# A change to a kernel

A Trainium2 kernel in raw Bass. Each change is traced through the code before it is run; then its result is given, and at the end why.

## The inputs

From the reference program:

~~~python
kernel_name = 'mk_flamingo_gated_d2_seqx_r4_1c288c'
~~~

The reference program's inputs, by name, type and shape:

~~~text
x: float32 [2, 512, 256]
ctx_768: float32 [2, 1024, 192]
mask_BxS2_bk0: bool [2, 1024]
g_xattn: float32 [2]
g_ffn: float32 [2]
L0_xattn_ln_x_g: float32 [192]
L0_xattn_ln_x_b: float32 [192]
L0_xattn_ln_l_g: float32 [256]
L0_xattn_ln_l_b: float32 [256]
L0_xattn_qn_g: float32 [64]
L0_xattn_kn_g: float32 [64]
L0_xattn_Wq: float32 [256, 256]
L0_xattn_Wkv: float32 [512, 192]
L0_xattn_Wlkv: float32 [512, 256]
L0_xattn_Wo: float32 [256, 256]
L0_xattn_bo: float32 [256]
L0_ffn_k0: bool [512, 1024]
L0_ffn_k1: bool [1024, 1024]
L0_ffn_k2: bool [1024, 256]
L0_ffn_s0: float32 []
L0_ffn_s1: float32 []
L0_ffn_s2: float32 []
L1_xattn_Wq: float32 [256, 1024]
L1_xattn_Wk: float32 [192, 1024]
L1_xattn_Wv: float32 [192, 1024]
L1_xattn_Wo: float32 [1024, 256]
L1_xattn_bo: float32 [256]
L1_ffn_gate_w: float32 [16, 256]
L1_ffn_gate_bias: float32 [16]
L1_ffn_w1: float32 [16, 192, 256]
L1_ffn_w2: float32 [16, 256, 192]
L1_ffn_w3: float32 [16, 192, 256]
L1_ffn_ws1: float32 [192, 256]
L1_ffn_ws2: float32 [256, 192]
L1_ffn_ws3: float32 [192, 256]
~~~

## The kernel

This version passes the check below. Parts that the changes do not touch are left out, as marked.

~~~python
from contextlib import ExitStack
import concourse.bass as bass
from concourse import mybir
from concourse.alu_op_type import AluOpType as ALU
F32 = mybir.dt.float32
F32R = mybir.dt.float32r
U8 = mybir.dt.uint8
U32 = mybir.dt.uint32
ACT = mybir.ActivationFunctionType
AX = mybir.AxisListType
P = 128
NB, S, D = 2, 512, 256
KT = D // P
TT = S // P
NCTX, DC = 1024, 192
DC1 = DC - P
CT = NCTX // P
DH = 64
NK0 = NCTX + S
NK1 = NCTX
HG = 4
NG1 = 1024 // DH // HG
UNITS = 16
BLOCKS = UNITS // 2
FF = 1024
MT = FF // P
# ... lines 27 to 29 left out
SCALE = DH ** -0.5
# ... lines 31 to 36 left out
CTX_BANKS = [3, 4, 2, 5]
# ... lines 38 to 44 left out
R_LN, R_W, R_XC = 0, 4096, 10240
R_AT = 2048
R_ATT0 = 14336
R_ATT1 = 18432
R_COLS = 40960
# ... lines 50 to 57 left out
def program(nc, stack, x_d, ctx_d, ctxT_d, mask_d, cst_d, bo_d, gbias_d, w0_d, k0_d, k1_d, k2_d, w1_d,
            gw_d, we_d, eye_d, ones_d, iota_d, out_d, comb_d):
    def sb(name, shape, dt=F32):
        return stack.enter_context(nc.sbuf_tensor(name, shape, dt))
    def sem(name):
        return stack.enter_context(nc.semaphore(name))
    R = sb("R", [P, R_COLS], F32R)
# ... lines 65 to 81 left out
    LNH0 = R[:, R_LN:R_LN + 1024].rearrange("p (k n) -> p k n", k=KT)
    LNL0 = R[:, R_LN + 1024:R_LN + 2048].rearrange("p (k n) -> p k n", k=KT)
    LNH = R[:, R_LN:R_LN + 2048].rearrange("p (k n) -> p k n", k=KT)
    LNL = R[:, R_LN + 2048:R_LN + 4096].rearrange("p (k n) -> p k n", k=KT)
    XC0 = [R[:, R_XC + 2048 * j:R_XC + 2048 * (j + 1)].rearrange("p (k n) -> p k n", k=2) for j in range(2)]
    XC1 = [R[:, R_XC + 4096 * j:R_XC + 4096 * (j + 1)].rearrange("p (k n) -> p k n", k=2) for j in range(2)]
    zero = R[:, 9728:9728 + P]
    pair1_keys = [FA[:, 2560:3072], FA[:, 3584:4096]]
    WH = R[:, R_W:R_W + W0_COLS]
    WL = R[:, R_W + W0_COLS:R_W + 2 * W0_COLS]
    xn = [FA[:, 1536 + D * t:1536 + D * (t + 1)] for t in range(TT)]
    late0 = [FA[:, 2048 + D * t:2048 + D * (t + 1)] for t in range(TT)]
    late1 = [FA[:, 2048:2304], FA[:, 2304:2560], FA[:, 3584:3840], FA[:, 3840:4096]]
    early = [wst[:, 1536:1792], wst[:, 1792:2048], xs[:, 0:256], xs[:, 256:512]]
    latent_aff = [[FA[:, 2560:3072], FA[:, 3072:3584]], [FA[:, 3584:4096], FA[:, 1024:1536]]]
    ctx_v = [buf[:, 0:CT * DC].rearrange("p (t n) -> p t n", t=CT) for buf in (FA, wst)]
    ctx_aff = [[FB[:, 1792 + 512 * kt:2304 + 512 * kt] for kt in range(2)],
               [FA[:, 1536 + 512 * kt:2048 + 512 * kt] for kt in range(2)]]
    PS = stack.enter_context(nc.psum_tensor("PS", [P, 8, 512], F32))
    class Attention:
        def __init__(self, layer):
            self.layer = layer
            nk = NK0 if layer == 0 else NK1
            self.nk, self.kt, self.ng, self.nb = nk, nk // P, nk // 512, nk // 512
            at = R_ATT0 if layer == 0 else R_ATT1
            def take(cols):
                nonlocal at
                at += cols
# ... lines 110 to 116 stand in the diff
                self.at = [[take(1024).rearrange("p (j n) -> p j n", j=2) for _ in range(2)]] * NB
            else:
                self.at = [[R[:, at_b + 1024 * j:at_b + 1024 * (j + 1)].rearrange("p (j n) -> p j n", j=2)
                            for j in range(2)] for at_b in (R_AT, R_XC)]
            self.probs = FA[:, 0:2 * nk].rearrange("p (r n) -> p r n", r=2)
            self.tmp = FA[:, 3072:3584].rearrange("p (r n) -> p r n", r=2)
            self.wo = (W0 if layer == 0 else W1)["wo"]
            self.score = [PS[:, 3 * r:3 * r + self.nb, :].rearrange("p b n -> p (b n)") for r in range(2)]
        def turn(self, u, g_):
            if g_ == 0:
                return PS[:, 6, :]
            return PS[:, 2, :] if self.layer == 1 else PS[:, 3 * (u % 2) + g_, :]
    L0, L1 = Attention(0), Attention(1)
    halves = [(slice(0, DH), slice(DH, P)), (slice(DH, P), slice(0, DH))]
    def key_block(i):
# ... lines 132 to 138 stand in the diff
    mask8 = FB[:, NK0:NK0 + 256].bitcast(U8)
    at32 = FB[:, 1792:2816].rearrange("p (j n) -> p j n", j=2)
    h1 = [R[:, 18432 + 8192 * j:18432 + 8192 * (j + 1)].rearrange("p (k n) -> p k n", k=MT) for j in range(2)]
    fw0 = R[:, 34816:36864].rearrange("p (k n) -> p k n", k=KT)
    fw1 = R[:, 36864:38912].rearrange("p (r k n) -> p r k n", r=2, k=MT)
    fh2 = R[:, 38912:40960].rearrange("p (r j n) -> p r j n", r=2, j=2)
    fw2 = R[:, 9216:9728].rearrange("p (r n) -> p r n", r=2)
    hf = FA[:, 0:1024].rearrange("p (r n) -> p r n", r=2)
    k0b = FA[:, 2560:3584].bitcast(U8).rearrange("p (k n) -> p k n", k=4)
    k12b = FB[:, 2048:2688].bitcast(U8).rearrange("p (r n) -> p r n", r=2)
    ew = [[R[:, R_W + 1536 * r + 768 * j:R_W + 1536 * r + 768 * (j + 1)] for j in range(2)] for r in range(2)]
    eh = R[:, 18432:20480].rearrange("p (r j n) -> p r j n", r=2, j=2)
    gw = [R[:, 9856 + 32 * j:9888 + 32 * j].rearrange("p (k n) -> p k n", k=KT) for j in range(2)]
    est = wst[:, 0:1536].rearrange("p (r n) -> p r n", r=2)
    silu = FA[:, 0:1024].rearrange("p (r n) -> p r n", r=2)
    hcomb = FA[:, 1024:2048].rearrange("p (r n) -> p r n", r=2)
    hful = FA[:, 2560:3584].rearrange("p (r n) -> p r n", r=2)
    comb = FB[:, 0:2048].rearrange("p (r n) -> p r n", r=2)
    gst = wst[:, 1536:1568]
    RT = FB[:, 2048:2816]
    comb_rows = [xs[0:E, :], FA[0:E, 3584:4096]]
    names = (
        "x_in0 x_in1 ctx_in mask_in cst_in bo_in w0_in0 w0_in1 w1_in k0_in k1_in0 k1_in1 ctxT_in0 ctxT_in1 gw_in we_in0 we_in1 comb_in0 comb_in1 "
        "comb_out stores zeroed gates bo_gated bo_added w0_split maskbias_ready "
        "ln_var ln_std ln_xn ln_turned ln_aff ln_hi ln_lo cx_var cx_std cx_xn cx_turned cx_aff cx_hi cx_lo "
        "qk0_done qk0_raw qk0_sq qk0_ss qk0_norm qk0_rr qk0_spread qk0_rb qk0_scaled qk0_hi qk0_lo qk0_lo_pool v0_done v0_hi v0_lo "
        "scored_context scored maxed expd turned p_hi p_lo pv_done o_tmp o_sum rsum rspread rbc at_norm at_hi at_lo wo_done x_att "
# ... lines 166 to 172 stand in the diff
            eng.wait_ge(s[name], value)
    class Steps:
        def __init__(self, eng, name):
            self.eng, self.sem, self.base, self.n = eng, s[name], 0, 0
        def __call__(self, ins):
            self.n += 1
            ins.then_inc(self.sem, 1)
        def wait(self):
            self.eng.wait_ge(self.sem, self.base + self.n)
    mm = nc.tensor.matmul
    eye_ap = eye[:, :]
    def three(pairs):
        out = []
        for (ah, al), (bh, bl) in pairs:
            out += [(ah, bh), (al, bh), (ah, bl)]
        return out
    def group(out, passes, skip=False):
        for n, (a, b) in enumerate(passes):
            last = mm(out, a, b, start=(n == 0), stop=(n == len(passes) - 1), skip_group_check=skip)
        return last
    def wcol(layer, name, kt, width, a, b):
        off = (W0 if layer == 0 else W1)[name] + kt * width
        return off + a, off + b
    def wpair(layer, name, kt, width, a, b, rows=P):
        lo, hi = wcol(layer, name, kt, width, a, b)
        return WH[0:rows, lo:hi], WL[0:rows, lo:hi]
    def context_passes(layer, name, width, a, b, xc, c, z, weights_first):
# ... lines 200 to 206 stand in the diff
    def _(sp):
        sp.sem_inc(s["f3_done"], AHEAD_F3)
        sp.sem_inc(s["e_y"], AHEAD_Y)
        sp.sem_inc(s["g_done"], AHEAD_G)
        sp.dma_start(x[:, 0:TT, :], x_d[0].rearrange("(t p) n -> p t n", p=P)).then_inc(s["x_in0"], 16)
        sp.dma_start(cst[:, 0:NC_], cst_d).then_inc(s["cst_in"], 16)
        sp.dma_start(eye[:, :], eye_d).then_inc(s["cst_in"], 16)
        sp.dma_start(cst[:, 20:36], gbias_d.partition_broadcast(P)).then_inc(s["cst_in"], 16)
        sp.dma_start(cst[:, 36:52], iota_d.partition_broadcast(P)).then_inc(s["cst_in"], 16)
        sp.dma_start(half_ones[:, :], ones_d).then_inc(s["cst_in"], 16)
        sp.dma_start(ctx_v[0], ctx_d[0].rearrange("(t p) n -> p t n", p=P)).then_inc(s["ctx_in"], 16)
        sp.dma_start(wst[:, 0:CHUNK], w0_d[:, 0:CHUNK]).then_inc(s["w0_in0"], 16)
        sp.dma_start(wst[:, CHUNK:2 * CHUNK], w0_d[:, CHUNK:2 * CHUNK]).then_inc(s["w0_in1"], 16)
        sp.dma_start(mask8, mask_d[0:1, :].partition_broadcast(P)).then_inc(s["mask_in"], 16)
        sp.dma_start(x[:, TT:2 * TT, :], x_d[1].rearrange("(t p) n -> p t n", p=P)).then_inc(s["x_in1"], 16)
        sp.dma_start(bo[:, :], bo_d[0:1, :].partition_broadcast(P)).then_inc(s["bo_in"], 16)
        sp.wait_ge(s["w0_split"], 1)
        sp.dma_start(wst[:, 0:CHUNK], w0_d[:, 2 * CHUNK:3 * CHUNK]).then_inc(s["w0_in0"], 16)
        sp.wait_ge(s["w0_split"], 3)
        sp.dma_start(ctx_v[1], ctx_d[1].rearrange("(t p) n -> p t n", p=P)).then_inc(s["ctx_in"], 16)
        sp.wait_ge(s["maskbias_ready"], 1)
        sp.dma_start(mask8, mask_d[1:2, :].partition_broadcast(P)).then_inc(s["mask_in"], 16)
        sp.wait_ge(s["bo_added"], NB)
        sp.dma_start(bo[:, :], bo_d[1:2, :].partition_broadcast(P)).then_inc(s["bo_in"], 16)
        sp.wait_ge(s["turned"], 2 * UNITS * L0.ng)
# ... lines 232 to 237 left out
        def context_load(c):
            kt, h = c // 2, c % 2
            for to in ((0,) if kt == 0 else (0, DC1)):
                rows = P if kt == 0 else DC1
# ... lines 242 to 252 left out
        for m in range(2, MT):
# ... lines 254 to 288 left out
        for t in range(NB * TT):
            sp.wait_ge(s["out_ready"], t + 1)
# ... lines 291 to 293 left out
    def _(pool):
        step = Steps(pool, "pool_step")
        g = nc.gpsimd
        def split(hi, lo, src):
            step(g.tensor_scalar(hi, src, 1.0, 0.0, ALU.mult, ALU.add))
            step.wait()
            return g.tensor_tensor(lo, src, hi.bitcast(F32), ALU.subtract)
        def pair1_low(C, count):
            for n in range(2):
                pool.wait_ge(s["pj_hi"], count + n)
                for h, (rows, other) in enumerate(halves):
                    cols = slice(512 * n, 512 * n + 512)
                    g.tensor_tensor(L1.k[other, 2 + h, cols], pair1_keys[n][rows, :], L1.k[rows, 2 + h, cols].bitcast(F32),
                                    ALU.subtract).then_inc(s["k_lo"], 1)
                    pool.wait_ge(s["k_lo"], 4 * (C - 2) + 2 * n + h + 1)
        def stack_low(c, n):
            return g.tensor_scalar(WH[DC1:P, c:c + n], WL[DC1:P, c:c + n].bitcast(F32), 1.0, 0.0, ALU.mult, ALU.add)
        def copy_queries(L, C, count):
            name = "qk0_hi" if L.layer == 0 else "pj_hi"
            pool.wait_ge(s[name], count)
            for slot in range(HG):
                rows, other = halves[slot % 2]
                pool.sem_inc(s["pool_free"], 1)
                g.tensor_scalar(L.q[other, slot, :], L.q[rows, slot, :].bitcast(F32), 1.0, 0.0, ALU.mult,
# ... lines 318 to 323 stand in the diff
            last = split(WH[:, c * CHUNK:(c + 1) * CHUNK], WL[:, c * CHUNK:(c + 1) * CHUNK], src)
            if c == W0["kv"] // CHUNK + 1:
                step(last)
                step.wait()
                last = stack_low(W0["kv"] + 512, 512)
            last.then_inc(s["w0_split"], 1)
            if c == W0["kv"] // CHUNK + 1:
                pool.wait_ge(s["w0_split"], c + 1)
        for b in range(NB):
            pool.wait_ge(s["ln_xn"], 2 * b + 1)
            pool.wait_ge(s["bo_gated"], 1)
            for t in range(TT):
                last = g.tensor_tensor(x[:, b * TT + t, :], x[:, b * TT + t, :], bo[:, :], ALU.add)
            last.then_inc(s["bo_added"], 1)
            pool.wait_ge(s["cx_hi"], 4 * b + 4)
            pool.wait_ge(s["bo_added"], b + 1)
            g.tensor_scalar(XC0[0][DC1:P, 1, :], XC0[0][0:DC1, 1, :].bitcast(F32), 1.0, 0.0, ALU.mult,
# ... lines 341 to 346 stand in the diff
                pool.wait_ge(s["qk0_lo_pool"], 8 * b + i + 1)
        pool.wait_ge(s["at_lo"], 4)
        pool.wait_ge(s["wo_done"], 4)
        g.memset(zero.bitcast(F32), 0.0).then_inc(s["zeroed"], 1)
        for m in range(MT):
            pool.wait_ge(s[f"k1_in{m % 2}"], 32 * (m // 2 + 1))
            if m >= 2:
                pool.wait_ge(s["f3_done"], AHEAD_F3 + 2 * m - 2)
            step(g.tensor_scalar(fw1[:, m % 2].rearrange("p k n -> p (k n)"), k12b[:, m % 2, 0:FF], 2.0, -1.0, ALU.mult, ALU.add))
            step.wait()
            g.tensor_scalar(fw2[:, m % 2], k12b[:, m % 2, FF:FF + D], 2.0, -1.0, ALU.mult, ALU.add).then_inc(s["fw1_ready"], 1)
            if m == 1:
                for c in range(4):
                    kt, h = c // 2, c % 2
                    pool.wait_ge(s[f"ctxT_in{h}"], 16 if kt == 0 else 48)
                    cols = slice(1024 * h, 1024 * h + 1024)
                    split(XC1[0][:, kt, cols], XC1[1][:, kt, cols], FB[:, cols]).then_inc(s["xc_lo"], 1)
                pool.wait_ge(s["w1_in"], 16)
                n = W1["wo"]
                step(split(WH[:, 0:n], WL[:, 0:n], wst[:, 0:n]))
                step.wait()
                stack_low(W1["k"] + 256, 256)
                stack_low(W1["v"] + 256, 256).then_inc(s["w1q_split"], 1)
                pool.wait_ge(s["w1q_split"], 1)
                split(WH[:, n:W1_COLS], WL[:, n:W1_COLS], wst[:, n:W1_COLS]).then_inc(s["w1o_split"], 1)
        for b in range(NB):
            pool.wait_ge(s["ln_xn"], 2 * NB + NB + b + 1)
            pool.wait_ge(s["bo_gated"], 2)
# ... lines 375 to 380 stand in the diff
        with pool.Fori(1, NG1) as i:
            copy_queries(L1, 2 * i + 1, 28 * i - 14 + 2)
            pair1_low(2 * i + 1, 28 * i - 14 + 5)
            pool.wait_ge(s["w1_in"], 16 * i + 16)
            pool.wait_ge(s["pj_done"], 28 * i)
            n = W1["wo"]
            pool.sem_inc(s["pool_free"], 1)
            g.tensor_scalar(WH[:, 0:n], wst[:, 0:n], 1.0, 0.0, ALU.mult, ALU.add).then_inc(s["pool_step"], 1)
            pool.wait_ge(s["pool_step"], step.n + 3 * (i - 1) + 1)
            g.tensor_tensor(WL[:, 0:n], wst[:, 0:n], WH[:, 0:n].bitcast(F32), ALU.subtract).then_inc(s["pool_step"], 1)
            pool.wait_ge(s["pool_step"], step.n + 3 * (i - 1) + 2)
            pool.sem_inc(s["pool_free"], 1)
            stack_low(W1["k"] + 256, 256)
            stack_low(W1["v"] + 256, 256).then_inc(s["w1q_split"], 1)
            pool.wait_ge(s["w1q_split"], i + 1)
            copy_queries(L1, 2 * i + 2, 28 * i + 2)
            pair1_low(2 * i + 2, 28 * i + 5)
            pool.wait_ge(s["wo_done"], 4 + 4 * i)
            pool.sem_inc(s["pool_free"], 1)
            g.tensor_scalar(WH[:, n:W1_COLS], wst[:, n:W1_COLS], 1.0, 0.0, ALU.mult, ALU.add).then_inc(s["pool_step"], 1)
            pool.wait_ge(s["pool_step"], step.n + 3 * (i - 1) + 3)
            g.tensor_tensor(WL[:, n:W1_COLS], wst[:, n:W1_COLS], WH[:, n:W1_COLS].bitcast(F32),
                            ALU.subtract).then_inc(s["w1o_split"], 1)
            pool.wait_ge(s["w1o_split"], i + 1)
        step.n += 3 * (NG1 - 1)
        copy_queries(L1, 2 * NG1 + 1, 28 * NG1 - 14 + 2)
# ... lines 407 to 409 left out
        split(gw[0].rearrange("p k n -> p (k n)"), gw[1].rearrange("p k n -> p (k n)"), gst).then_inc(s["gw_split"], 1)
# ... lines 411 to 413 left out
        with pool.Fori(0, ET // 2) as i:
            for r in range(2):
                pool.wait_ge(s[f"we_in{r}"], 16 * i + 16)
                if r == 1:
                    pool.wait_ge(s["wo_done"], 4 + 4 * NG1)
                pool.wait_ge(s["g_done"], AHEAD_G + 4 * i + 2 * r - 2)
                pool.sem_inc(s["pool_free"], 1)
                g.tensor_scalar(ew[r][0][:, 0:512], est[:, r, 0:512], 1.0, 0.0, ALU.mult, ALU.add).then_inc(s["pool_step"], 1)
                pool.wait_ge(s["pool_step"], base + 4 * i + 2 * r + 1)
                g.tensor_tensor(ew[r][1][:, 0:512], est[:, r, 0:512], ew[r][0][:, 0:512].bitcast(F32),
                                ALU.subtract).then_inc(s["e_split_in"], 1)
                pool.wait_ge(s["e_y"], AHEAD_Y + 4 * i + 2 * r - 2)
                pool.sem_inc(s["pool_free"], 1)
                g.tensor_scalar(ew[r][0][:, 512:768], est[:, r, 512:768], 1.0, 0.0, ALU.mult, ALU.add).then_inc(s["pool_step"], 1)
                pool.wait_ge(s["pool_step"], base + 4 * i + 2 * r + 2)
                g.tensor_tensor(ew[r][1][:, 512:768], est[:, r, 512:768], ew[r][0][:, 512:768].bitcast(F32),
                                ALU.subtract).then_inc(s["e_split_out"], 1)
    @block.tensor
    def _(pe):
        def ln_turn(n, banks, tokens=xn):
            pe.wait_ge(s["ln_xn"], n)
            for kt in range(KT):
                for t in range(TT):
                    last = nc.tensor.transpose(PS[:, banks[kt], t * P:t * P + P], tokens[t][:, kt * P:kt * P + P], eye_ap)
            last.then_inc(s["ln_turned"], 1)
        def scores(L, C, u, n):
# ... lines 440 to 446 stand in the diff
                pe.wait_ge(s["p_lo"], G0 + L.ng * (u - 2) + n + 1)
# ... lines 448 to 454 stand in the diff
                last.then_inc(s["scored_context"], 1)
        def attention(L, b, C, filler=None):
            U0, K0 = UNITS * C, BLOCKS * C
            G0 = L.ng * UNITS * C if L.layer == 0 else 32 * C + 32
            def turn(u, g_):
                G = G0 + L.ng * u + g_
                if g_ == 0:
                    pe.wait_ge(s["expd"], U0 + u + 1)
                if L.layer == 1 or g_ == 0:
                    first(pe, "p_lo", G - L.ng + 1)
                out = L.turn(u, g_)
                for i in range(4):
                    c = (4 * g_ + i) * P
                    last = nc.tensor.transpose(out[:, i * P:i * P + P], L.probs[:, u % 2, c:c + P], eye_ap)
                last.then_inc(s["turned"], 1)
            def values(k, half):
                hd = 2 * (k // 4) + k % 2
                if half == 0:
                    pe.wait_ge(s["p_lo"], G0 + L.ng * (2 * k + 2))
                    first(pe, "o_sum", K0 + k)
                n = L.kt // 2
                for kt in range(half * n, half * n + n):
                    for j in range(2):
                        last = mm(PS[:, 7, 0:256], L.v[:, kt, hd, :], L.pt[j][:, k % 2, kt, :],
                                  start=(kt == 0 and j == 0), stop=(kt == L.kt - 1 and j == 1))
                if half == 1:
                    last.then_inc(s["pv_done"], 1)
            if L.layer == 0:
                pe.wait_ge(s["q_twice"], HG * C + HG)
# ... lines 484 to 489 stand in the diff
                    for n in range(L.nb):
                        scores(L, C, u, n)
            first(pe, "x_att", 2 * C - 1)
            for u in range(UNITS + 2):
                if u < UNITS:
                    for g_ in range(L.ng):
                        turn(u, g_)
                if L.layer == 0 and u + 2 == UNITS // 2:
                    pe.wait_ge(s["qk0_lo"], 8 * b + 8)
                    pe.wait_ge(s["qk0_lo_pool"], 8 * b + 8)
                if L.layer == 1 and u + 2 == UNITS // 2:
                    pe.wait_ge(s["k_lo"], 4 * (C - 1))
                if u + 2 < UNITS:
                    scores(L, C, u + 2, 0)
                    if L.layer == 1:
                        scores(L, C, u + 2, 1)
                elif filler:
                    filler(u)
                if u == 2:
                    first(pe, "x_att", 2 * C)
                    if L.layer == 1:
                        pe.wait_ge(s["ln_lo"], 4 * NB + 4)
                if u >= 2:
                    values(u // 2 - 1, u % 2)
                if u + 2 < UNITS and L.layer == 0:
# ... lines 515 to 523 left out
        def out_project(L, b, C):
            pe.wait_ge(s["at_lo"], 2 * C + 2)
            for w in range(2):
                for e in range(2):
                    tt = 2 * w + e
                    pairs = [(tuple(L.at[b][j][:, p, tt * P:tt * P + P] for j in range(2)),
                              (WH[:, L.wo + p * D:L.wo + p * D + D], WL[:, L.wo + p * D:L.wo + p * D + D]))
                             for p in range(2)]
                    last = group(PS[:, 6 + w, e * D:e * D + D], three(pairs))
                last.then_inc(s["wo_done"], 1)
        pe.wait_ge(s["cst_in"], 80)
        def context_turn(b, gg):
            pe.wait_ge(s["cx_xn"], b + 1)
            for kt in range(2):
                rows = P if kt == 0 else DC1
                for t in range(4):
                    last = nc.tensor.transpose(PS[0:rows, CTX_BANKS[2 * gg + kt], t * P:t * P + P],
                                               ctx_v[b][:, 4 * gg + t, kt * P:kt * P + rows], eye_ap)
                last.then_inc(s["cx_turned"], 1)
        ln_turn(2, LN_BANKS[0])
        context_turn(0, 0)
        context_turn(0, 1)
        for b in range(NB):
            pe.wait_ge(s["ln_lo"], 2 * b + 2)
# ... lines 548 to 553 stand in the diff
                    last = mm(PS[:, 4, i * 8 + tt * 2:i * 8 + tt * 2 + 2],
                              FB[:, 1792 + 512 * (i % 2) + tt * P:1792 + 512 * (i % 2) + tt * P + P],
                              half_ones[:, :], start=True, stop=True)
                last.then_inc(s["qk0_ss"], 1)
            lat = [(LNH0[:, kt, :], LNL0[:, kt, :]) for kt in range(KT)]
            for i in range(8):
                if i >= 4:
                    pe.wait_ge(s["qk0_sq"], 8 * b + i - 3)
                if i < 2:
                    passes = three([(wpair(0, "q", kt, 256, i * P, i * P + P), lat[kt]) for kt in range(KT)])
                else:
                    p, n = (i - 2) // 3, (i - 2) % 3
                    if n < 2:
                        passes = context_passes(0, "kv", 512, p * P, p * P + P, XC0, n * 512, n * 512 + 512, True)
                    else:
                        passes = three([(wpair(0, "lkv", kt, 512, p * P, p * P + P), lat[kt]) for kt in range(KT)])
                group(PS[:, i % 4, :], passes).then_inc(s["qk0_done"], 1)
                if i >= 1:
                    square_sums(i - 1)
            square_sums(7)
            def value_tile(t):
                if t >= 3:
                    pe.wait_ge(s["v0_lo"], 12 * b + t - 2)
                if t < CT:
                    passes = context_passes(0, "kv", 512, 256, 512, XC0, t * P, t * P + P, False)
# ... lines 579 to 595 left out
            def next_norm(u):
                if u == UNITS:
                    pe.wait_ge(s["p_lo"], L0.ng * (UNITS * b + UNITS - 1))
                    ln_turn(2 * NB + b, LN_BANKS[0], early)
            attention(L0, b, b, next_norm)
            pe.wait_ge(s["p_lo"], L0.ng * UNITS * (b + 1))
# ... lines 602 to 607 left out
            out_project(L0, b, b)
        pe.wait_ge(s["fw0_ready"], KT)
        for j in range(2 * MT):
            h, m = j // MT, j % MT
# ... lines 612 to 624 left out
        pe.wait_ge(s["f_lo"], 2 * MT)
        def ffn2(j, m, r, h):
            if h == 0:
                pe.wait_ge(s["fw1_ready"], m + 1)
            pe.wait_ge(s["f_act"], 2 * MT + j - 3)
            passes = [(fw1[:, r, kt, :], X[:, kt, h * 512:h * 512 + 512]) for kt in range(MT) for X in h1]
            group(PS[:, (2 * r + h) % 4, :], passes).then_inc(s["f2_done"], 1)
        def ffn3(j, r, h):
            pe.wait_ge(s["f_lo"], 2 * MT + j + 1)
# ... lines 634 to 640 left out
        with pe.Fori(0, MT // 2 - 1) as i:
# ... lines 642 to 644 left out
        base = 2 * MT - 4
        for c in range(4):
            if c < 3:
                ffn2(base + c + 1, MT - 2 + (c + 1) // 2, (c + 1) // 2, (c + 1) % 2)
# ... lines 649 to 674 left out
        def heads(g_, more):
            for b in range(NB):
# ... lines 677 to 686 left out
                attention(L1, b, C, next_projections if nxt else None)
# ... lines 688 to 696 left out
                    pe.wait_ge(s["at_norm"], 2 * C + 2)
                    project(1 - b, J1, range(8, 14))
                else:
                    pe.wait_ge(s["gw_split"], 1)
                    router(0)
                if b == 0:
                    pe.wait_ge(s["w1o_split"], g_ + 1)
                out_project(L1, b, C)
                if nxt:
                    first_scores(C + 1, J1, 1)
        def first_scores(C, J1, u):
            if u == 0:
                pe.wait_ge(s["q_twice"], HG * C + HG)
            pe.wait_ge(s["pj_lo"], J1 + (14 if u else 6))
            for n in range(L1.nb):
                scores(L1, C, u, n)
        pe.wait_ge(s["w1q_split"], 1)
        pe.wait_ge(s["xc_lo"], 4)
        pe.wait_ge(s["f_act"], 4 * MT)
        project(0, 0, range(12), FIRST_ORDER, FIRST_BANKS)
        pe.wait_ge(s["pj_lo"], 10)
        ln_turn(3 * NB + 1, LN_BANKS[0])
        pe.wait_ge(s["ln_lo"], 4 * NB + 2)
# ... lines 720 to 725 stand in the diff
        with pe.Fori(0, NG1 - 1) as g_:
            heads(g_, True)
        heads(NG1 - 1, False)
        def zero_banks(w):
            return mm(PS[:, w, :], zero, LNH[:, 0, 0:512], start=True, stop=False, skip_group_check=True)
        def gate_up(j, tile, r, h):
            if h == 0:
                pe.wait_ge(s["e_split_in"], tile + 1)
            first(pe, "e_full", j - 1)
            for part in (1, 0):
                c = part * 256
                pairs = [((ew[r][0][:, c + kt * P:c + kt * P + P], ew[r][1][:, c + kt * P:c + kt * P + P]),
                          (LNH[:, kt, h * 512:h * 512 + 512], LNL[:, kt, h * 512:h * 512 + 512]))
                         for kt in range(KT)]
                group(PS[:, 2 * h + part, :], three(pairs)).then_inc(s["g_done" if part == 0 else "u_done"], 1)
        def down(j, tile, r, h):
            if h == 0:
                pe.wait_ge(s["e_split_out"], tile + 1)
            pe.wait_ge(s["e_lo"], j + 1)
            for tt in range(TT):
                T = TT * h + tt
                for a, w in three([((eh[:, h, 0, tt * P:tt * P + P], eh[:, h, 1, tt * P:tt * P + P]),
                                    (ew[r][0][:, 512:768], ew[r][1][:, 512:768]))]):
# ... lines 749 to 786 left out
    def _(act):
        a_ = nc.scalar.activation
        col = {n: cst[:, i:i + 1] for i, n in enumerate(CONST)}
        def ln_root(n, cols=TT):
            act.wait_ge(s["ln_var"], n)
            a_(rstd[:, 8:8 + cols], rstd[:, 0:cols], ACT.Sqrt).then_inc(s["ln_std"], 1)
# ... lines 793 to 796 left out
        def exp(L, C, u):
            U0 = UNITS * C
            G0 = L.ng * UNITS * C if L.layer == 0 else 32 * C + 32
# ... lines 800 to 806 left out
        def attention(L, b, C, filler=None):
            U0, K0 = UNITS * C, BLOCKS * C
            G0 = L.ng * UNITS * C if L.layer == 0 else 32 * C + 32
            def out_copy(k):
# ... lines 811 to 813 left out
                a_(L.tmp[DH * h:DH * h + DH, k % 2, :], PS[0:DH, 7, 0:256], ACT.Copy).then_inc(s["o_tmp"], 1)
            if L.layer == 0:
# ... lines 816 to 846 left out
        def context(b, i):
            gg, kt = i // 2, i % 2
            rows = P if kt == 0 else DC1
            act.wait_ge(s["cx_turned"], 4 * b + i + 1)
            first(act, "cx_lo", 4 * b + i - 1)
            src = PS[0:rows, CTX_BANKS[i], :]
            gain = dict(bias=col[f"ln_x_b{kt}"][0:rows], scale=col[f"ln_x_g{kt}"][0:rows])
            a_(ctx_aff[b][kt][0:rows, :], src, ACT.Identity, **gain).then_inc(s["cx_aff"], 1)
            a_(XC0[0][0:rows, kt, gg * 512:gg * 512 + 512], src, ACT.Identity, **gain).then_inc(s["cx_hi"], 1)
# ... lines 856 to 861 left out
        for b in range(NB):
# ... lines 863 to 876 left out
            def value_hi(t):
                act.wait_ge(s["v0_done"], 12 * b + t + 1)
                a_(L0.v[:, t, :, 0:DH], PS[:, 5 + t % 3, 0:256].rearrange("p (h c) -> p h c", h=HG),
# ... lines 880 to 882 left out
            for i in range(8):
                value_hi(3 + i)
                act.wait_ge(s["qk0_scaled"], 8 * b + i + 1)
                p, cols = key_block(i)
                for h, (rows, other) in enumerate(halves):
                    last = a_((L0.q if i < 2 else L0.k)[rows, 2 * p + h, cols], FA[rows, 512 * i:512 * i + 512], ACT.Copy)
# ... lines 889 to 898 left out
            attention(L0, b, b, next_norm)
            out_hi(L0, b, b)
# ... lines 901 to 903 left out
        for j in range(2 * MT):
# ... lines 905 to 912 left out
        with act.Fori(0, MT // 2) as i:
            for c in range(4):
                act.wait_ge(s["f2_done"], 4 * i + c + 1)
                act.wait_ge(s["f_lo"], 2 * MT + 4 * i + c - 1)
                a_(hf[:, c % 2, :], PS[:, c, :], ACT.Relu, scale=tg[:, 5:6]).then_inc(s["f_act"], 1)
        def project_hi(C, J0, jobs, order=range(14), banks=PROJ_BANKS):
            for n in jobs:
                j = order[n]
                act.wait_ge(s["pj_done"], J0 + n + 1)
                src = PS[:, banks[n], :]
                if j < 6:
                    for h, (rows, other) in enumerate(halves):
                        if j < 2:
                            ins = a_(L1.q[rows, 2 * j + h, :], src[rows, :], ACT.Copy, scale=SCALE)
                        else:
                            p, c = (j - 2) // 2, (j - 2) % 2 * 512
                            ins = a_(L1.k[rows, 2 * p + h, c:c + 512], src[rows, :], ACT.Copy)
                else:
                    ins = a_(L1.v[:, j - 6, :, 0:DH], src[:, 0:256].rearrange("p (h c) -> p h c", h=HG), ACT.Copy)
                if j in (4, 5):
                    first(act, "k_lo", 4 * (C - 2))
                    ins = a_(pair1_keys[j - 4], src, ACT.Copy)
                ins.then_inc(s["pj_hi"], 1)
        def heads(g_, more):
            for b in range(NB):
# ... lines 938 to 945 left out
                attention(L1, b, C, next_projections if nxt else next_norm)
                if nxt:
                    project_hi(C + 1, J1, range(4, 10))
                    exp(L1, C + 1, 0)
                else:
                    ln_split(3 * NB + 1, 0, LNH)
                out_hi(L1, b, C)
# ... lines 953 to 960 left out
        exp(L1, NB, 0)
# ... lines 962 to 982 left out
    def _(dve):
        step = Steps(dve, "dve_step")
        v = nc.vector
        def inc(ins, name):
            ins.then_inc(s[name], 1)
        def statistics(src, tiles, means, var, inv):
            for t in range(tiles):
                last = v.bn_stats(st6[:, t, :], src(t))
# ... lines 991 to 999 left out
        def norm_statistics(src):
            inc(statistics(src, TT, mv, rstd[:, 4:8], rstd[:, 0:TT]), "ln_var")
        def norm_apply(n, src, dst=xn):
            dve.wait_ge(s["ln_std"], n)
            for t in range(TT):
                last = v.tensor_scalar(dst[t], src(t), mv[:, t, 0:1], rstd[:, 8 + t:9 + t], ALU.subtract, ALU.mult)
            inc(last, "ln_xn")
        def norm(n, src, dst=xn):
            norm_statistics(src)
            norm_apply(n, src, dst)
# ... lines 1010 to 1020 left out
        def split_norm(n, b, banks=None):
            for kt in range(KT):
                dve.wait_ge(s["ln_hi"], 2 * (n - 1) + kt + 1)
                cols = slice(b * S, b * S + S)
                inc(v.tensor_tensor(LNL[:, kt, cols], PS[:, (banks or LN_BANKS[b])[kt], :], LNH[:, kt, cols].bitcast(F32), ALU.subtract), "ln_lo")
        def maximum(L, C, u):
            U0 = UNITS * C
            r = u % 2
            if L.layer == 0:
# ... lines 1030 to 1042 left out
        def attention(L, b, C, filler=None):
            U0, K0 = UNITS * C, BLOCKS * C
            G0 = L.ng * UNITS * C if L.layer == 0 else 32 * C + 32
            def split(u):
                for g_ in range(L.ng):
                    dve.wait_ge(s["p_hi"], G0 + L.ng * u + g_ + 1)
                    hi, lo = (L.pt[j][:, (u // 2) % 2, 4 * g_:4 * g_ + 4, (u % 2) * P:(u % 2) * P + P] for j in range(2))
                    turned = L.turn(u, g_).rearrange("p (t n) -> p t n", t=4)
                    inc(v.tensor_tensor(lo, turned, hi.bitcast(F32), ALU.subtract), "p_lo")
            def out_sum(k):
# ... lines 1053 to 1056 left out
                rows = slice(DH * h, DH * h + DH)
                inc(v.tensor_tensor(at32[rows, p, qh * 256:qh * 256 + 256], PS[DH:P, 7, 0:256], L.tmp[rows, k % 2, :],
                                    ALU.add), "o_sum")
            def spread_sums():
# ... lines 1061 to 1064 left out
                for p in range(2):
                    for qh in range(2):
                        src = rr[:, 8 * p + 4 * qh:8 * p + 4 * qh + 4].rearrange("p (h q) -> p q h", h=2)
                        dst = FA[:, 512 * p + 256 * qh:512 * p + 256 * qh + 256].rearrange("p (q h c) -> p q h c", q=2, h=2)
                        last = v.tensor_copy(dst, src.unsqueeze(3).to_broadcast([P, 2, 2, DH]))
                    inc(last, "rspread")
            if L.layer == 0:
                maximum(L, C, 0)
            for u in range(UNITS + 3):
# ... lines 1074 to 1077 left out
                if u < UNITS:
                    split(u)
# ... lines 1080 to 1092 left out
        def out_add(L, b, C):
            first(dve, "x_att", 2 * C)
            for w in range(2):
                dve.wait_ge(s["wo_done"], 2 * C + w + 1)
                xt = x[:, b * TT + 2 * w:b * TT + 2 * w + 2, :].rearrange("p t n -> p (t n)")
                inc(v.scalar_tensor_tensor(xt, PS[:, 6 + w, :], tg[:, L.layer:L.layer + 1], xt, ALU.mult, ALU.add), "x_att")
# ... lines 1099 to 1105 left out
        step(v.tensor_scalar(tg[:, 7:8], cst[:, q_:q_ + 1], SCALE, None, ALU.mult))
# ... lines 1107 to 1111 left out
        def context_lo(b, i):
            gg, kt = i // 2, i % 2
            rows = P if kt == 0 else DC1
            cols = slice(gg * 512, gg * 512 + 512)
            dve.wait_ge(s["cx_hi"], 4 * b + i + 1)
            inc(v.tensor_tensor(XC0[1][0:rows, kt, cols], ctx_aff[b][kt][0:rows, :],
                                XC0[0][0:rows, kt, cols].bitcast(F32), ALU.subtract), "cx_lo")
# ... lines 1119 to 1134 left out
        for b in range(NB):
# ... lines 1136 to 1154 left out
            def value_lo(t):
                dve.wait_ge(s["v0_hi"], 12 * b + t + 1)
                inc(v.tensor_tensor(L0.v[:, t, :, DH:P], PS[:, 5 + t % 3, 0:256].rearrange("p (h c) -> p h c", h=HG),
                                    L0.v[:, t, :, 0:DH].bitcast(F32), ALU.subtract), "v0_lo")
            def spread(i):
# ... lines 1160 to 1162 left out
                inc(v.tensor_copy(FB[:, c:c + 512].rearrange("p (n c) -> p n c", c=DH),
                                  rr[:, 8 * i:8 * i + 8].unsqueeze(2).to_broadcast([P, 8, DH])), "qk0_spread")
# ... lines 1165 to 1189 left out
            attention(L0, b, b, next_norm)
            out_norm(L0, b)
            out_lo(L0, b, b)
# ... lines 1193 to 1200 left out
            out_add(L0, b, b)
        dve.wait_ge(s["x_att"], 4)
        norm(2 * NB + 2, x_tiles(1))
        def ffn_split(j, r, hi, lo):
# ... lines 1205 to 1207 left out
            inc(v.tensor_tensor(lo, hf[:, r, :], hi.bitcast(F32), ALU.subtract), "f_lo")
        for j in range(2 * MT):
            h, m = j // MT, j % MT
            if j == 6:
                split_norm(NB + 2, 1)
            ffn_split(j, j % 2, h1[0][:, m, h * 512:h * 512 + 512], h1[1][:, m, h * 512:h * 512 + 512])
        with dve.Fori(0, MT // 2) as i:
            for c in range(4):
                dve.wait_ge(s["f3_done"], AHEAD_F3 + 4 * i + c - 1)
                ffn_split(2 * MT + 4 * i + c, c % 2, fh2[:, c % 2, 0, :], fh2[:, c % 2, 1, :])
        def x_update(gate, name, banks=range(4)):
            for w in banks:
                xt = x[:, 2 * w:2 * w + 2, :].rearrange("p t n -> p (t n)")
                last = v.scalar_tensor_tensor(xt, PS[:, 4 + w, :], tg[:, gate:gate + 1], xt, ALU.mult, ALU.add)
                if name == "out_ready":
                    last.then_inc(s[name], 2)
            return last
        def project_lo(J0, jobs, order=range(14), banks=PROJ_BANKS):
            for n in jobs:
                j = order[n]
                dve.wait_ge(s["pj_hi"], J0 + n + 1)
                if j in (4, 5):
                    dve.wait_ge(s["pj_lo"], J0 + n)
                    dve.sem_inc(s["pj_lo"], 1)
                    continue
                src = PS[:, banks[n], :]
# ... lines 1234 to 1240 stand in the diff
                            ins = v.tensor_tensor(L1.k[other, 2 * p + h, cols], src[rows, :],
                                                  L1.k[rows, 2 * p + h, cols].bitcast(F32), ALU.subtract)
                else:
                    ins = v.tensor_tensor(L1.v[:, j - 6, :, DH:P], src[:, 0:256].rearrange("p (h c) -> p h c", h=HG),
                                          L1.v[:, j - 6, :, 0:DH].bitcast(F32), ALU.subtract)
                inc(ins, "pj_lo")
        def heads(g_, more):
            for b in range(NB):
                C = 2 * g_ + b + 2
                nxt = b == 0 or more
                J1 = 28 * g_ + 14 * (b + 1)
                def next_projections(u):
                    project_lo(J1, {UNITS: range(2), UNITS + 1: range(2, 4)}.get(u, ()))
                def next_norm(u):
                    if u == 1:
                        dve.wait_ge(s["x_att"], 2 * C)
                        norm_statistics(x_tiles(0))
                    elif u == 4:
                        dve.wait_ge(s["k_lo"], 4 * (C - 1))
                        norm_apply(4 * NB + 1, x_tiles(0), late0)
                attention(L1, b, C, next_projections if nxt else next_norm)
                if not nxt:
                    split_norm(3 * NB + 1, 0)
                if nxt:
                    project_lo(J1, range(4, 6))
                out_norm(L1, C)
                if nxt:
                    project_lo(J1, range(6, 8))
                    maximum(L1, C + 1, 0)
                    project_lo(J1, range(8, 10))
                out_lo(L1, b, C)
                if nxt:
                    project_lo(J1, range(10, 14))
                out_add(L1, b, C)
        dve.wait_ge(s["bo_in"], 32)
        inc(v.tensor_scalar(bo[:, :], bo[:, :], tg[:, 1:2], None, ALU.mult), "bo_gated")
        def ffn_out(b):
            dve.wait_ge(s["f3_done"], AHEAD_F3 + 2 * MT - 1 + b)
# ... lines 1279 to 1292 left out
        maximum(L1, NB, 0)
# ... lines 1294 to 1324 left out
        def do(ins):
            step(ins)
# ... lines 1327 to 1393 left out
        for b in range(NB):
            dve.wait_ge(s["e_y"], AHEAD_Y + 2 * ET - 1 + b)
            x_update(3, "out_ready", range(2 * b, 2 * b + 2))
def kernel(**inputs):
# ... lines 1398 to 1401 left out
    def pack(*parts):
        out = []
        for w in parts:
            rows, cols = w.shape
            tiles = -(-rows // 128)
            full = np.zeros((tiles * 128, cols), w.dtype)
# ... lines 1408 to 1410 left out
            out.append(full.reshape(tiles, 128, cols).transpose(1, 0, 2).reshape(128, tiles * cols))
        return np.concatenate(out, axis=1)
    w0 = pack(a["L0_xattn_Wq"].T, a["L0_xattn_Wlkv"].T, a["L0_xattn_Wkv"].T, a["L0_xattn_Wo"].T)
    w1 = np.stack([pack(*[a[f"L1_xattn_{n}"][:, 256 * g:256 * g + 256] for n in ("Wq", "Wk", "Wv")],
# ... lines 1415 to 1422 left out
    k1 = np.stack([pack(a["L0_ffn_k1"][:, 128 * m:128 * m + 128]) for m in range(MT)])
    k2 = a["L0_ffn_k2"].reshape(MT, 128, D)
# ... lines 1425 to 1438 left out
    half_ones[:DH, 0] = half_ones[DH:, 1] = 1 / DH
    arrays = {
# ... lines 1441 to 1444 left out
        "w1": w1, "gw": pack(a["L1_ffn_gate_w"].T), "we": we, "eye": np.eye(128, dtype=np.float32),
# ... lines 1446 to 1455 left out
~~~

## The check

Each version is built for the chip and then run in the instruction-level simulator with its race detector on. The run must end, and the outputs must be finite and agree with the reference within bounds. A version can fail by a data race, a semaphore race, a deadlock, NaN or inf, wrong values, a read of memory that it has not written, or a refusal by the build. The simulator fills memory that was never written with NaN and refuses most reads of bytes that still belong to an earlier tile.

## Change 1, to the kernel above

~~~diff
--- before.py
+++ after.py
@@ -110,7 +110,7 @@
                 return R[:, at - cols:at]
             self.q = take(HG * 512).rearrange("p (j n) -> p j n", j=HG)
             self.k = take(HG * nk).rearrange("p (j n) -> p j n", j=HG)
-            self.q_lo = (take(1024) if layer == 1 else R[:, R_AT:R_AT + 1024]).rearrange("p (j n) -> p j n", j=2)
+            self.q_lo = (take(HG * 512) if layer == 1 else R[:, R_AT:R_AT + HG * 512]).rearrange("p (j n) -> p j n", j=HG)
             self.v = take(self.kt * 512).rearrange("p (t h c) -> p t h c", h=HG, c=P)
             self.pt = [take(2 * self.kt * 256).rearrange("p (r t n) -> p r t n", r=2, t=self.kt) for _ in range(2)]
             if layer == 1:
@@ -132,7 +132,7 @@
         return (i, slice(0, 512)) if i < 2 else ((i - 2) // 3, slice((i - 2) % 3 * 512, (i - 2) % 3 * 512 + 512))
     def key_low(eng, i, h):
         (rows, other), (p, cols) = halves[h], key_block(i)
-        lo = L0.q_lo[rows, p, cols] if i < 2 else L0.k[other, 2 * p + h, cols]
+        lo = L0.q_lo[rows, 2 * p + h, cols] if i < 2 else L0.k[other, 2 * p + h, cols]
         hi = (L0.q if i < 2 else L0.k)[rows, 2 * p + h, cols]
         return eng.tensor_tensor(lo, FA[rows, 512 * i:512 * i + 512], hi.bitcast(F32), ALU.subtract)
     maskbias = FB[:, 0:NCTX]
@@ -166,7 +166,7 @@
         "q_twice k_lo cx_twice pj_done pj_hi pj_lo w1q_split w1o_split xc_lo "
         "fw0_ready fw1_ready f1_done f2_done f_act f_hi f_lo f3_done x_ffn "
         "ones_set gw_split gate_done gate_sig rt_comb rt_turned rt_copied e_split_in e_split_out g_done u_done e_comb e_silu e_full e_hi e_lo e_y "
-        "out_ready dve_step pool_step pool_free").split()
+        "out_ready qlo_zeroed xc_zeroed dve_step pool_step pool_free").split()
     s = {n: sem(n) for n in names}
     def first(eng, name, value):
         if not isinstance(value, int) or value > 0:
@@ -200,7 +200,7 @@
         w0, w1 = wpair(layer, name, 0, width, a, b), wpair(layer, name, 1, width, a, b)
         x0 = tuple(xc[j][:, 0, c:z] for j in range(2))
         pairs = [(w0[0], x0[0]), (w0[1], x0[0]), (w0[0], x0[1]),
-                 (w1[0], xc[0][:, 1, c:z]), (w1[0][0:DC1], xc[1][0:DC1, 1, c:z])]
+                 (w1[0], xc[0][:, 1, c:z]), (w1[0], xc[1][:, 1, c:z])]
         return pairs if weights_first else [(x_, w) for w, x_ in pairs]
     block = stack.enter_context(nc.Block())
     @block.sync
@@ -318,6 +318,14 @@
                                 ALU.add).then_inc(s["q_twice"], 1)
                 pool.wait_ge(s["q_twice"], HG * C + slot + 1)
             pool.sem_inc(s["pool_free"], 1)
+        def zero_spare_queries(L, count):
+            for h, (rows, other) in enumerate(halves):
+                spare = L.q_lo.rearrange("p (a h) n -> p h a n", h=2)[other, h]
+                g.memset(spare.bitcast(F32), 0.0).then_inc(s["qlo_zeroed"], 1)
+                pool.wait_ge(s["qlo_zeroed"], count + h + 1)
+        g.memset(XC0[1][DC1:P, 1, :].bitcast(F32), 0.0).then_inc(s["xc_zeroed"], 1)
+        pool.wait_ge(s["xc_zeroed"], 1)
+        zero_spare_queries(L0, 0)
         for c in range(W0_COLS // CHUNK):
             pool.wait_ge(s[f"w0_in{c % 2}"], 16 * (c // 2 + 1))
             src = wst[:, (c % 2) * CHUNK:(c % 2) * CHUNK + CHUNK]
@@ -341,6 +349,8 @@
                             ALU.add).then_inc(s["cx_twice"], 1)
             pool.wait_ge(s["cx_twice"], b + 1)
             copy_queries(L0, b, 8 * b + 2)
+            if b == 1:
+                zero_spare_queries(L0, 2)
             for i in range(8):
                 pool.wait_ge(s["qk0_hi"], 8 * b + i + 1)
                 key_low(g, i, 1).then_inc(s["qk0_lo_pool"], 1)
@@ -375,6 +385,8 @@
             for t in range(TT):
                 last = g.tensor_tensor(x[:, b * TT + t, :], x[:, b * TT + t, :], bo[:, :], ALU.add)
             last.then_inc(s["bo_added"], 1)
+        pool.wait_ge(s["f2_done"], 2 * MT)
+        zero_spare_queries(L1, 4)
         pool.wait_ge(s["bo_added"], 2 * NB)
         copy_queries(L1, 2, 14)
         pair1_low(2, 5)
@@ -440,7 +452,6 @@
             U0 = UNITS * C
             G0 = L.ng * UNITS * C if L.layer == 0 else 32 * C + 32
             p, h, qt = u // 8, (u // 2) % 2, ((u // 4) % 2) * 2 + u % 2
-            rows = slice(DH * h, DH * h + DH)
             if n == 0:
                 first(pe, "expd", U0 + u - 1)
             elif L.layer == 0 and u >= 2:
@@ -448,7 +459,7 @@
             tok, keys = slice(qt * P, qt * P + P), slice(n * 512, n * 512 + 512)
             last = group(L.score[u % 2][:, keys],
                          [(L.q[:, 2 * p + h, tok], L.k[:, 2 * p + h, keys]),
-                          (L.q_lo[rows, p, tok], L.k[rows, 2 * p + h, keys])])
+                          (L.q_lo[:, 2 * p + h, tok], L.k[:, 2 * p + h, keys])])
             if n == L.nb - 1:
                 last.then_inc(s["scored"], 1)
             elif n == 1:
@@ -484,6 +495,7 @@
                 pe.wait_ge(s["qk0_lo"], 8 * b + 5)
                 pe.wait_ge(s["qk0_lo_pool"], 8 * b + 5)
                 pe.wait_ge(s["qk0_scaled"], 8 * b + 8)
+                pe.wait_ge(s["qlo_zeroed"], 2 * b + 2)
                 for u in (0, 1):
                     if u == 1:
                         pe.wait_ge(s["v0_lo"], 12 * b + 12)
@@ -548,6 +560,7 @@
             pe.wait_ge(s["cx_lo"], 4 * b + 4)
             pe.wait_ge(s["cx_twice"], b + 1)
             pe.wait_ge(s["w0_split"], 3)
+            pe.wait_ge(s["xc_zeroed"], 1)
             def square_sums(i):
                 pe.wait_ge(s["qk0_sq"], 8 * b + i + 1)
                 for tt in range(TT):
@@ -720,6 +733,7 @@
         project(0, 0, range(12, 14), FIRST_ORDER, FIRST_BANKS)
         pe.wait_ge(s["x_ffn"], NB)
         pe.wait_ge(s["pj_lo"], 14)
+        pe.wait_ge(s["qlo_zeroed"], 6)
         first_scores(NB, 0, 0)
         first_scores(NB, 0, 1)
         ln_turn(3 * NB + 2, SPARE_BANKS)
@@ -1234,7 +1248,7 @@
                 if j < 6:
                     for h, (rows, other) in enumerate(halves):
                         if j < 2:
-                            ins = v.scalar_tensor_tensor(L1.q_lo[rows, j, :], src[rows, :], SCALE,
+                            ins = v.scalar_tensor_tensor(L1.q_lo[rows, 2 * j + h, :], src[rows, :], SCALE,
                                                          L1.q[rows, 2 * j + h, :].bitcast(F32), ALU.mult, ALU.subtract)
                         else:
                             p, cols = (j - 2) // 2, slice((j - 2) % 2 * 512, (j - 2) % 2 * 512 + 512)
~~~

### Trace

1. The hunks, in order.
- H1: `q_lo` grows from 1024 to 2048 columns, shape [128, 4, 512]. L0 uses R 2048..4096; L1 uses a `take`, which shifts `L1.v` and `L1.pt` by 1024.
- H2: `key_low` writes `L0.q_lo[rows, 2*p+h, cols]` for i < 2.
- H3: new semaphores `qlo_zeroed` and `xc_zeroed`.
- H4: the last context pass uses all 128 rows of `w1[0]` and `xc[1][:, 1, c:z]`, for XC0 and XC1.
- H5: Pool memsets `XC0[1][64:128, 1, :]`, then the L0 spare rows (`qlo_zeroed` 1, 2).
- H6: Pool zeroes the L0 spare rows again at b == 1 (3, 4).
- H7: Pool waits `f2_done >= 16`, then zeroes the L1 spare rows (5, 6).
- H8, H9: `scores` reads 128 rows of `q_lo` and `k`.
- H10 to H12: PE waits `qlo_zeroed >= 2b+2`, `xc_zeroed >= 1`, `qlo_zeroed >= 6`.
- H13: DVE writes `L1.q_lo[rows, 2*j+h, :]`.

2. Layout in R columns. L0: q 14336..16384, k 16384..22528; `q_lo` is not taken, so nothing shifts. `L0.at[0]` is 2048..3072 (j=0) and 3072..4096 (j=1), so `L0.q_lo` now covers both halves. `LNH0` and `LNL0` end at 2048. L1: q 18432..20480, k 20480..24576, `q_lo` 24576..26624, v 26624..30720, pt 30720..34816 and 34816..38912, at 38912..39936 and 39936..40960. The end equals `R_COLS` = 40960 exactly, which fits.

3. Spare pattern. Slot = 2a+h, and `[other, h]` selects partitions `other` of slots h and h+2. Writers put data in `rows` of slot 2p+h, so the partition sets are disjoint. The new pass computes q_lo·k over `rows` plus 0·k_lo over `other`. `L.k[:, 2p+h, keys]` is already read whole by the first pass of the same group, so it is written and finite. The sum is unchanged. The memset on a `bitcast(F32)` view is a GpSimd write to SBUF starting at partition 0 or 64, a legal memory for that engine.

4. Semaphore counts. `qlo_zeroed` goes 1, 2 (start), 3, 4 (b = 1), 5, 6 (L1). Each increment is followed by a Pool wait for that value. PE waits for 2, 4 and 6. `xc_zeroed` reaches 1 once. Every wait has one possible meeting set.

5. Is the b = 1 re-zero ordered after PE reads `L0.at[0]` in `out_project(L0, 0, 0)`? It follows `copy_queries(L0, 1, 10)`, which waits `qk0_hi >= 10`. ACT produces that after `qk0_scaled >= 10`, which derives from the `qk0_done` matmuls of batch 1. Those come after `out_project(L0, 0, 0)` in PE order, and the Trainium skill, "TensorE: Matmul & The Clock Gate", states that matmuls complete in program order. The DVE link between `qk0_done` and `qk0_scaled` is left out, but the data dependence requires it. Pool's `key_low` writes come later still. The DVE and Pool writes of slots 2 and 3 (i = 1, 3072..4096) need `hi` from ACT's copy, so they are behind the same chain. For b = 0 the `at[0]` writes follow `pv_done` of the last block, after every score matmul. Closed.

6. XC0 spare rows. `XC0[1]` is 12288..14336, with kt=1 at 13312..14336. `context_lo` writes only `[0:rows]` = 0..64 there. `L0.at[1]` is 10240..12288, below it. The zero survives both batches, and PE waits `xc_zeroed`. `w1[0][64:128]` holds the `stack_low` copy, already read whole by the fourth pass, so it is finite and multiplied by zero.

7. XC1 rows 64..128 at kt=1: does the same zero exist? `XC1[1]` is 14336..18432, with kt=1 at 16384..18432. The diff adds no memset for it. The writer is `split(XC1[0][:, kt, cols], XC1[1][:, kt, cols], FB[:, cols])`, over all 128 partitions. The load `for to in ((0,) if kt == 0 else (0, DC1))` with `rows = DC1` puts the 64 kt=1 rows at partition 0 and again at partition 64. The Pool wait agrees: `16 if kt == 0 else 48` is one DMA, then two more. So `XC1[0][64:128, 1]` is x_hi, as the stacked fourth pass needs, and `XC1[1][64:128, 1]` is x_lo rather than zero.

8. Effect on the value. `WH[64:128]` at kt=1 is W_lo after `stack_low(W1["k"] + 256, 256)`. The fifth pass was W_hi·x_lo; it becomes W_hi·x_lo + W_lo·x_lo. The true product is (W_hi+W_lo)(x_hi+x_lo), so the added term is the lo·lo part that `three` drops. It moves the result toward the exact value. The bytes are written and PE waits `xc_lo >= 4` and `w1q_split >= 1`. The body of `project` is left out, and the finding holds if it calls `context_passes` with XC1. No fault.

9. L1 zeroing against `h1`. `h1[0]` is 18432..26624, so 24576..26624 is m = 6, 7. The last readers are the `ffn2` matmuls. PE issues j = 0..15: the last ones are `base + c + 1` = 13, 14, 15 with base 12. ACT consumes `f2_done` up to 4·3+3+1 = 16, which agrees with `2 * MT`. DVE's writes to `h1` precede these via `f_lo >= 16`. The memset is ordered after the last read.

10. Deadlock at `f2_done >= 16`? All `fw1_ready` increments come earlier on Pool. The preceding Pool loop already waits `ln_xn >= 7, 8`, which DVE produces around `ffn_out`, gated on `f3_done >= AHEAD_F3 + 15 + b`. `ffn2` needs nothing that Pool does later. PE's wait for 6 follows `pj_lo >= 14`. Pool reaches the memsets once `ln_xn` is 8; PE's `x_ffn >= NB` wait stands just above, and `ln_turn(3*NB+2)` comes after and only consumes `ln_xn`. Whether DVE emits `ln_xn` 8 before `maximum(L1, NB, 0)` is in left-out lines 1279 to 1292; `maximum` is printed after them. If norm 8 came after it, a cycle would form. `copy_queries(L1, 2, 14)` sits after the same loop and `first_scores` waits for its `q_twice`, so that dependency already exists in the passing code and is met. No new cycle.

11. Shifted L1 buffers. `L1.v` now lies within `h1[1]` (26624..34816); it is written after projections, which PE issues after all `ffn2`. `pt[1]` now overlaps `fw0` and `fw1`; `at` overlaps `fh2`. Before the change `pt[1]` already reached 37888. `fw1` is last written before `fw1_ready` 8 and read by `ffn2`; `fh2` is read by `ffn3`. `pt` is written after `turned` and `at` after `pv_done`, both later PE instructions than the whole FFN. The DVE writes into `q_lo[rows]` follow `pj_hi`, so they are after the FFN as well, and are disjoint in partitions from the concurrent memset.

12. Does the L1 zero last? Across the head groups only `rows` are rewritten. `eh` is 18432..20480 and `gw` is 9856..9920, both outside 24576..26624. `XC1` ends at 18432. The zeros stay for all C.

13. Weighing. No certain fault appears. The riskiest new accesses are the L1 memset over `h1[0]`, closed by `pool.wait_ge(s["f2_done"], 2 * MT)`, and the b = 1 memset over `L0.at[0]`, closed through `qk0_hi >= 10`. The unzeroed XC1 rows add only the lo·lo term. The forecast is a pass.

Verdict before the run: it passes the check (chance of passing: 82 in 100).

### Result

The version failed with a data race.

~~~text
RaceCondition: Serialization hazard (Pool instruction with Q7 core 4 writing SBUF partitions 64-79 then Pool instruction with Q7 core 0 writing SBUF partitions 64-79): the earlier instruction is Pool instruction #90 and engine Pool is only synchronized with Pool instructions through #82 when the current instruction issues; two Q7 cores both reading, or both writing, the same 16 SBUF partitions at the same time can corrupt data and hang the Pool engine (seen on trn2 hardware). Make the Pool engine wait for the earlier instruction's completion before it issues the current one.
Earlier instruction:
I-429 :  PL TensorTensor out=[dt.float32@x_set+1792:[[2048, 128], [1, 256]]] in=[dt.float32@x_set+1792:[[2048, 128], [1, 256]], dt.float32@bo_set:[[256, 128], [1, 256]]] op=AluOpType.add  update:S[bo_added]++1
Current instruction:
I-431 :  PL Memset wait:S[f2_done]>=16 out=[dt.float32@R_set+2646016:[[40960, 64], [1024, 2], [1, 512]]] mode=Const constant=0  update:S[qlo_zeroed]++1
~~~

## Trying a fix

The earlier instruction, I-429, is Pool #90: the last `x` add of the layer-1 `bo_added` loop. It starts at partition 0, so core 4 serves partitions 64-79. The current one, I-431, is the first memset of `zero_spare_queries(L1, 4)`: for h = 0 `other` is 64..128, the operand starts at partition 64, and core 0 serves 64-79. Its wait, `f2_done` >= 16, counts matmuls and says nothing of the adds; Pool is synchronized only through #82. The change placed the call above `pool.wait_ge(s["bo_added"], 2 * NB)`, which used to guard `copy_queries(L1, 2, 14)`. The repair must wait for the adds first; moving that existing wait up suffices and adds no count. The other printed calls are clean: one follows the `xc_zeroed` wait, the other the `q_twice` waits.

~~~diff
--- before.py
+++ after.py
@@ -386,7 +386,7 @@
                 last = g.tensor_tensor(x[:, b * TT + t, :], x[:, b * TT + t, :], bo[:, :], ALU.add)
             last.then_inc(s["bo_added"], 1)
+        pool.wait_ge(s["bo_added"], 2 * NB)
         pool.wait_ge(s["f2_done"], 2 * MT)
         zero_spare_queries(L1, 4)
-        pool.wait_ge(s["bo_added"], 2 * NB)
         copy_queries(L1, 2, 14)
         pair1_low(2, 5)
~~~

The two passes of each `bo_added` loop bring the count to 4, so the moved wait covers I-429 before I-431 issues. Each memset is still followed by its own `qlo_zeroed` wait, so `copy_queries` also starts clean. Pool's own earlier adds meet the wait, so it brings no deadlock. What remains is a second fault hidden behind this one, in the shifted `L1.v` and `L1.pt` or in left-out lines; the printed order supports a pass. Chance of passing: 88 in 100.

The patched version passed the check.

The run confirms that `bo_added` >= 4 before the first L1 memset removes the reported race and that no other fault shows in the check; the patched version was not run on a chip. The patch cures the fault: the last add's completion posts the fourth increment. It gives up only the overlap of the L1 memsets with those adds, and keeps the whole change.

## Why change 1 failed

The rule comes from the message: two different Q7 cores must not both read, or both write, the same 16 SBUF partitions without a completion wait between the instructions. It holds although one instruction writes `x` and the other `R`. In the passing kernel, Pool's wait on its own `bo_added` kept the partition-shifted work behind the adds.

The Trainium skill, "GPSIMD Engine Reference", states that consecutive Pool instructions are no barrier between cores. The message reports corruption and hangs on trn2; no chip run is shown.

The trace in hindsight. Step 9 closed with "The memset is ordered after the last read", having checked only the PE readers and the DVE writers of `h1`. Step 10 named the preceding Pool loop, but only for its `ln_xn` waits; no step compared the partitions its adds write with those of the memset. Step 4 checked "Each increment is followed by a Pool wait", which covers what follows a memset, not what precedes it. Step 3 treated a start at partition 64 as a legality question only. The unchecked assumption was that Pool instructions on different tensors need no ordering.

The diff context showed the gap: the new lines sit between `last.then_inc(s["bo_added"], 1)` and a wait by Pool on that same semaphore. Step 13 therefore called the memset closed by `f2_done` too early.

The layout and counts in steps 2, 9 and 11 recount correctly. The trace named no second fault; the unzeroed XC1 rows of step 7 remain in the patched version, which passed.

To carry over. When a Pool instruction is inserted before or after one whose operand starts at a different partition, check whether two different Q7 cores both read or both write the same 16 partitions, even in another tensor. If they do, Pool must wait for the earlier one's completion before it issues the later one. An existing wait by Pool on its own semaphore can mark such a boundary, so check on which side of it the new lines land.
